# A change to a kernel

A Trainium2 kernel in raw Bass. Each change is traced through the code before it is run; then its result is given, and at the end why.

## The inputs

From the reference program:

~~~python
kernel_name = 'mk_macaron_d4_jaxref_r8_22bfd1'
~~~

The reference program's inputs, by name, type and shape:

~~~text
L0_attn_x: float32 [4, 1024, 128]
L0_attn_qkv_w: float32 [128, 384]
L0_attn_qkv_b: float32 [384]
L0_attn_out_w: float32 [128, 128]
L0_attn_out_b: float32 [128]
L0_attn_g_attn: float32 [128]
L0_attn_b_attn: float32 [128]
L0_attn_g1: float32 [128]
L0_attn_b1: float32 [128]
L0_attn_g2: float32 [128]
L0_attn_b2: float32 [128]
L0_attn_w_ctx: float32 [128, 128]
L0_attn_w_x: float32 [128, 128]
L0_attn_b_inl: float32 [128]
L0_attn_ff_w1: float32 [128, 512]
L0_attn_ff_b1: float32 [512]
L0_attn_ff_w2: float32 [512, 128]
L0_attn_ff_b2: float32 [128]
L0_ffn_w_gate: float32 [352, 128]
L0_ffn_w_up: float32 [352, 128]
L0_ffn_w_down: float32 [128, 352]
L1_attn_W_qkv: float32 [128, 384]
L1_attn_b_qkv: float32 [384]
L1_attn_W_out: float32 [128, 128]
L1_attn_b_out: float32 [128]
L1_ffn_gate_w: float32 [8, 128]
L1_ffn_gate_up_proj: float32 [8, 1024, 128]
L1_ffn_down_proj: float32 [8, 128, 512]
L2_attn_W_qkv: float32 [128, 384]
L2_attn_W_out: float32 [128, 128]
L2_ffn_shared_w1: float32 [512, 128]
L2_ffn_shared_w2: float32 [128, 512]
L2_ffn_experts_w1: float32 [8, 512, 128]
L2_ffn_experts_w2: float32 [8, 128, 512]
L2_ffn_gate_w: float32 [8, 128]
L3_attn_Wq: float32 [128, 128]
L3_attn_Wk: float32 [128, 128]
L3_attn_Wv: float32 [128, 128]
L3_attn_Wo: float32 [128, 128]
L3_ffn_w1_w: float32 [512, 128]
L3_ffn_w1_s: float32 [512]
L3_ffn_w2_w: float32 [512, 128]
L3_ffn_w2_s: float32 [512]
L3_ffn_h1_w: float32 [512, 512]
L3_ffn_h1_s: float32 [512]
L3_ffn_h2_w: float32 [512, 512]
L3_ffn_h2_s: float32 [512]
L3_ffn_w3_w: float32 [128, 512]
L3_ffn_w3_s: float32 [128]
~~~

## The kernel

This version passes the check below. Parts that the changes do not touch are left out, as marked.

~~~python
import collections
import itertools
from contextlib import ExitStack, contextmanager
import numpy as np
import concourse.bass as bass
from concourse import mybir
F32 = mybir.dt.float32
BF16 = mybir.dt.bfloat16
U32 = mybir.dt.uint32
F32R = mybir.dt.float32r
ALU = mybir.AluOpType
ACT = mybir.ActivationFunctionType
# ... lines 13 to 15 left out
TILES = BATCH * SEQ // P
CT = 4
CW = CT * P
# ... lines 19 to 27 left out
    def sem(self, name):
        s = self.counters.enter_context(self.nc.semaphore(f"{self.name}_{name}"))
        self.sems.append(s)
        return s
# ... lines 32 to 47 left out
        for before in USED:
# ... lines 49 to 52 left out
        self.eng, self.sem, self.at = eng, sem, 0
    def start(self, value):
        self.base, self.at = value, 0
# ... lines 56 to 69 left out
def lower(eng, dst, src, up):
    return eng.tensor_tensor(dst.bitcast(F32R), src, up, ALU.subtract)
# ... lines 72 to 99 left out
    def power(self, p):
        p.wait_ge(self.s_mv, 1)
        p.tensor_tensor(self.ve[:, 0:self.n], self.mv[:, 0:self.n, 1], self.g.eps[:, 0:self.n], ALU.add).then_inc(self.s_ve, 1)
        p.wait_ge(self.s_ve, 1)
        p.tensor_tensor(self.rstd[:, 0:self.n], self.ve[:, 0:self.n], self.g.mhalf[:, 0:self.n], ALU.pow).then_inc(self.s_rstd, 1)
    def normalise(self, v):
        v.wait_ge(self.s_rstd, 1)
        for k in range(self.n):
            last = v.tensor_scalar(self.xn[:, k, :], flat(tile_of(self.g.x, k)), self.mv[:, k, 0:1],
                                   self.rstd[:, k:k + 1], ALU.subtract, ALU.mult)
        last.then_inc(self.s_xn, 1)
def taken_head(g):
    head, g.head = g.head, None
    return head
class Front:
    def __init__(self, st, g):
        self.g = g
        self.head = taken_head(g)
        self.stats = st.sb("ln_stats", [P, 2, CT, 6])
        self.mv = st.sb("ln_mv", [P, 2, CT, 2])
        self.ve = st.sb("ln_ve", [P, 2, CT])
        self.rstd = st.sb("ln_rstd", [P, 2, CT])
        self.xn = st.sb("ln_xn", [P, 2, CT, P])
        self.xT = st.sb("ln_xT", [P, 2, CW])
        self.dummy = st.sb("ln_dummy", [P, 1])
        self.psT = st.ps("ln_psT")
        self.s_stats, self.s_mv, self.s_ve, self.s_rstd, self.s_xn, self.s_turned, self.s_copied = (
            st.sem(n) for n in ("ln_stats", "ln_mv", "ln_ve", "ln_rstd", "ln_xn", "ln_turned", "ln_copied"))
    def tiles(self, c):
        return self.head.xn[:, 0:CT] if c == 0 and self.head else self.xn[:, c % 2]
    def statistics(self, v, c, u):
        if c == 0 and self.head:
            v.sem_inc(self.s_stats, 1)
            v.sem_inc(self.s_mv, 1)
            return
        for k in range(CT):
            last = v.bn_stats(self.stats[:, u, k, :], flat(tile_of(self.g.x, c * CT + k)))
        last.then_inc(self.s_stats, 1)
        v.wait_ge(self.s_stats, c + 1)
        v.memset(self.dummy[:], 0.0)
        for k in range(CT):
            last = v.bn_aggr(self.mv[:, u, k, :], self.stats[:, u, k, :])
        last.then_inc(self.s_mv, 1)
    def power(self, p, c, u):
        if isinstance(c, int) and c == 0 and self.head:
            p.sem_inc(self.s_ve, 1)
            p.sem_inc(self.s_rstd, 1)
            return
        p.wait_ge(self.s_mv, c + 1)
        p.tensor_tensor(self.ve[:, u, :], self.mv[:, u, :, 1], self.g.eps[:, 0:CT], ALU.add).then_inc(self.s_ve, 1)
        p.wait_ge(self.s_ve, c + 1)
        p.tensor_tensor(self.rstd[:, u, :], self.ve[:, u, :], self.g.mhalf[:, 0:CT], ALU.pow).then_inc(self.s_rstd, 1)
    def normalise(self, v, c, u, signal=True):
        if c == 0 and self.head:
            v.sem_inc(self.s_xn, 1)
            return
        v.wait_ge(self.s_rstd, c + 1)
        v.wait_ge(self.s_turned, c + 1)
        for k in range(CT):
            last = v.tensor_scalar(self.xn[:, u, k, :], flat(tile_of(self.g.x, c * CT + k)), self.mv[:, u, k, 0:1],
                                   self.rstd[:, u, k:k + 1], ALU.subtract, ALU.mult)
        if signal:
            last.then_inc(self.s_xn, 1)
        return last
    def turn(self, pe, c, u, source=None):
        pe.wait_ge(self.s_xn, c + 1)
        pe.wait_ge(self.s_copied, c + 1)
        for k in range(CT):
            last = pe.transpose(self.psT[:, k * P:(k + 1) * P], (source[:, u] if source else self.tiles(c))[:, k, :], self.g.ident[:])
        last.then_inc(self.s_turned, 1)
    def copy(self, a, c, u, scale=1.0, bias=0.0):
        a.wait_ge(self.s_turned, c + 3)
        a.activation(self.xT[:, u, :], self.psT[:], ACT.Identity, bias=bias, scale=scale).then_inc(self.s_copied, 1)
    def ready(self, pe, c):
        pe.wait_ge(self.s_copied, c + 2)
TOPK, EXPERTS = 2, 8
GT = 8
GROUPS_T = TILES // GT
SLOTS = TILES * TOPK + EXPERTS - 1
PAIRED = TILES * TOPK
# ... lines 180 to 185 stand in the diff
        self.table = sb("route_table", [P, sum(widths)])
        ends = list(itertools.accumulate(widths))
        self.before, self.slot, self.trash, self.steps, self.lower, self.lane, self.inside, self.token = (
            self.table[:, e - w:e] for e, w in zip(ends, widths))
        self.lower = self.lower.rearrange("p (a b) -> p a b", b=8)
        self.beforeb = sb("before_bf16", [P, P], BF16)
        self.laneb = sb("lane_bf16", [P, P], BF16)
        self.slotb = sb("slot_bf16", [P, SLOTS], BF16)
        self.ones = sb("ones_bf16", [P, P], BF16)
def sparse_stage(nc, g, name, parts, w_all, w_down, gate_w, gated, lines, room, xrows, ys, loaded, prefetch=None, ahead=0):
    st = Stage(nc, name)
    took = taken_head(g)
    head = Head(st, g, ahead) if ahead else None
    r = g.routes
    shared = not gated
    halves = 2 if gated else 1
    T, E = TILES, EXPERTS
    W = E * HID
# ... lines 204 to 211 stand in the diff
    lanes = room[:, 2048:2048 + GT * P].bitcast(BF16).rearrange("p (u k n) -> p u k n", u=2, k=GT)
    cells = room[:, 3072:3072 + GT * 2 * SLOTS].bitcast(BF16).rearrange("p (u k n) -> p u k n", u=2, k=GT)
    left = room[:, 4208 + YB * P:]
    def scratch(name, *shape):
        nonlocal left
        n = int(np.prod(shape))
        if left.shape[1] < n:
            return st.sb(name, [P, *shape])[:]
        taken, left = left[:, 0:n], left[:, n:]
        dims = "abc"[:len(shape)]
        return taken.rearrange(f"p ({' '.join(dims)}) -> p {' '.join(dims)}", **dict(zip(dims, shape)))
    XT = CHUNKS if shared else 2
    xT = st.sb("xT", [P, XT, CW])[:] if shared else h
    stats = st.sb("ln_stats", [P, GROUPS_T, GT, 6])
    mv = st.sb("ln_mv", [P, GROUPS_T, GT, 2])
    ve = st.sb("ln_ve", [P, GROUPS_T, GT])
    rstd = st.sb("ln_rstd", [P, GROUPS_T, GT])
    t1, t2, ones, oq = scratch("t1", T, E), scratch("t2", T, E), scratch("ones", TOPK, T, E), scratch("oq", TOPK, T, E)
    count, inc, over, step = scratch("count", E, T), scratch("inc", E, T), scratch("over", E, T), scratch("step", SLOTS, 7)
    tops = st.sb("tops", [P, TOPK, T])
    pick = st.sb("pick", [P, T])
    diff = st.sb("diff", [P, T])
    fall = st.sb("fall", [P, T])
    share = st.sb("share", [P, T])
    weight = st.sb("weight", [P, TOPK, T])
    tot = st.sb("tot", [P, E], BF16)
    tiles_e = st.sb("tiles_e", [P, E])
    tri = st.sb("tri", [P, E, E])
    prev = st.sb("prev", [P, E])
    base = st.sb("base", [P, E])
    posf = st.sb("posf", [P, PAIRED])
    hi = st.sb("hi", [P, PAIRED])
    lo = st.sb("lo", [P, PAIRED])
    f1, f2, f3, f4 = (st.sb(f"f{i}", [P, SLOTS]) for i in range(4))
    rowi = st.sb("row_index", [P, SLOTS], U32)
    dest = st.sb("dest_index", [P, SLOTS], U32)
    woff = st.sb("woff", [P, SLOTS], U32)
    x_hi, x_lo = st.sb("x_hi", [P, 2, P]), st.sb("x_lo", [P, 2, P])
    h_all = st.sb("h_all", [P, 2, CW]) if shared else None
    bank = [st.ps(f"bank{i}") for i in range(8)]
    ps_g, ps_p, ps_t, ps_l = bank[0], bank[3], bank[4:6], bank[6]
    ps_d = [bank[1 + c % 2 if c < 4 else 1] for c in range(CHUNKS)]
    A, B, psH = (bank[0:2], (bank[2], bank[7]), bank[4:6]) if gated else (bank[4:6], None, bank[6:8])
    psX, psY = bank[3], bank[6] if gated else bank[2]
    (s_stats, s_mv, s_ve, s_rstd, s_xn, s_stored, s_turned, s_copied, s_logits, s_chain, s_fall, s_tot, s_cells, s_table,
     s_wl) = (st.sem(n) for n in (
        "stats", "mv", "ve", "rstd", "xn", "stored", "turned", "copied", "logits", "chain", "fall", "tot", "cells", "table",
        "w_loaded"))
    s_sup, s_sh, s_sdn, s_sadd = (st.sem(n) for n in ("sh_up", "sh_h", "sh_down", "sh_added"))
    s_xt, s_xhi, s_xlo, s_gate, s_up, s_silu, s_h, s_ht, s_hc, s_down, s_y = (
        st.sem(n) for n in ("x_turned", "x_hi", "x_lo", "gate", "up", "silu", "h", "h_turned", "h_copied", "down", "y"))
    s_yl = [st.sem(f"y_loaded{i}") for i in range(4)]
    s_scaled = st.sem("scaled")
    s_aside = st.sem("lanes_aside")
    OTHERS = (1, 3, 5, 7)
    s_first, s_pair, s_sum = st.sem("cells_first"), st.sem("pair"), st.sem("sum")
    s_row, s_sc = g.s_row[R], g.s_scattered
    rows0 = [g.sparse_runs % 2 * 16 * len(range(i, SLOTS, R)) for i in range(R)]
    outs0 = [g.sparse_runs * 16 * len(range(i, SLOTS, YB)) for i in range(YB)]
    g.sparse_runs += 1
    DIFF, TOTAL, PLACED = 12, 15, 27
    ROWS, DEST, WOFF, WEIGHTS = PLACED + 4, PLACED + 7, PLACED + 10, PLACED + 15
    UNITS = 4 * CHUNKS if shared else 0
    EARLY, CHOOSING, PLACING, ASIDE = ((2, 4, 6), 3, 3, 1) if shared else ((), 0, 0, 0)
    AT = 4
    BEFORE = len(EARLY) + CHOOSING + PLACING + ASIDE * (GROUPS_T * TOPK - 1)
    def group(i):
        return took.xn if i == 0 and took else xn[:, i * GT:(i + 1) * GT, :]
    with st.block() as block:
        @block.sync
        def _(sp):
            for part, t in zip(parts, (up_hi, up_lo)):
                for f in range(halves):
                    cols = slice(f * W, (f + 1) * W)
                    sp.dma_start(t[:, cols], part[:, cols]).then_inc(s_wl, 16)
            for i in range(GROUPS_T):
                sp.wait_ge(s_xn, 2 * i + 2)
                to = xrows.rearrange("(p t) n -> p t n", t=T)[:, i * GT:(i + 1) * GT, :]
                sp.dma_start(to, group(i)).then_inc(s_stored, 16)
            if prefetch:
                prefetch(sp)
            for i in range(YB):
                sp.wait_ge(s_sc[i], outs0[i] + 16 * len(range(i, SLOTS, YB)))
            sp.wait_ge(s_stored, 16 * GROUPS_T)
            for c in range(CHUNKS):
                if c >= 4:
                    sp.wait_ge(s_sum, c - 3)
                src = ys[0:YROWS, :].rearrange("(p r t) n -> p r t n", r=TOPK, t=T)[:, :, c * CT:(c + 1) * CT, :]
                for rank in range(TOPK):
                    sp.dma_start(both[:, c % 4, rank], src[:, rank]).then_inc(s_yl[c % 4], 16)
        @block.gpsimd
        def _(p):
            def power(i):
                if i == 0 and took:
                    p.sem_inc(s_ve, 1)
                    p.sem_inc(s_rstd, 1)
                    return
                p.wait_ge(s_mv, i + 1)
                p.tensor_tensor(ve[:, i, :], mv[:, i, :, 1], g.eps[:], ALU.add).then_inc(s_ve, 1)
                p.wait_ge(s_ve, i + 1)
                p.tensor_tensor(rstd[:, i, :], ve[:, i, :], g.mhalf[:], ALU.pow).then_inc(s_rstd, 1)
            for i in range(GROUPS_T):
                power(i)
            p.wait_ge(s_chain, DIFF)
            p.tensor_tensor(fall[:], g.inv_e[:, 0:1].to_broadcast([P, T]), diff[:], ALU.pow).then_inc(s_fall, 1)
            p.wait_ge(s_chain, PLACED)
            for n in range(GROUPS_T * TOPK):
                if n >= 2:
                    p.wait_ge(s_table, n - 1)
                for k in OTHERS:
                    j = n * GT + k
                    last = p.tensor_scalar(lanes[:, n % 2, k, :], r.laneb[:], lo[:, j:j + 1], None, ALU.is_equal)
                last.then_inc(s_aside, 1)
            def gather(s):
                if s >= R:
                    p.wait_ge(s_xt, s - R + 1)
                p.indirect_dma_start(xr[:, s % R, :], None, xrows, bass.IndirectOffsetOnAxis(ap=rowi[:, s:s + 1], axis=0)).then_inc(s_row[s % R], 16)
            def scatter(s):
                p.wait_ge(s_y, s + 1)
# ... lines 331 to 343 stand in the diff
        @block.tensor
        def _(pe):
            def turn(c):
                pe.wait_ge(s_xn, c + 1)
                if c >= 2:
                    pe.wait_ge(s_copied, c - 1)
                for k in range(CT):
                    mm = pe.transpose(ps_t[c % 2][:, k * P:(k + 1) * P], group(c // 2)[:, c % 2 * CT + k, :], g.ident[:])
                mm.then_inc(s_turned, 1)
            def logits(c):
                pe.wait_ge(s_copied, c + 1)
                for k in range(CT):
                    at = (c * CT + k) * E
                    mm = pe.matmul(ps_l[:, at:at + E], xT[:, c % XT, k * P:(k + 1) * P], gate_w,
                                   start=(c == 0 and k == 0), stop=(k == CT - 1), skip_group_check=True)
                mm.then_inc(s_logits, 1)
            units = iter(range(UNITS))
            def all_down(i):
                c, j = i // 4, i % 4
                pe.wait_ge(s_sh, i + 1)
                if j == 0 and c >= 2:
                    pe.wait_ge(s_sadd, c - 1 if c <= 4 else c)
                for k in range(CT):
                    mm = pe.matmul(ps_d[c][:, k * P:(k + 1) * P], h_all[:, i % 2, k * P:(k + 1) * P],
                                   w_down[:, E * HID + j * P:E * HID + (j + 1) * P], start=(j == 0 and k == 0),
                                   stop=(j == 3 and k == CT - 1), skip_group_check=True)
                mm.then_inc(s_sdn, 1)
            def always(n):
                for i in itertools.islice(units, n):
                    if i:
                        pe.wait_ge(s_sh, i)
                    c, j = i // 4, i % 4
                    pe.matmul(ps_g[:], w_all[:, j * P:(j + 1) * P], xT[:, c, :], start=True, stop=True).then_inc(s_sup, 1)
                    if i and i != BEFORE:
                        all_down(i - 1)
                    if i == UNITS - 1:
                        all_down(i)
            for sem, n in loaded:
                pe.wait_ge(sem, n)
            turn(0)
            for c in range(CHUNKS):
                if c + 1 < CHUNKS:
                    turn(c + 1)
                logits(c)
                if c in EARLY:
                    always(1)
            always(CHOOSING)
            pe.wait_ge(s_chain, TOTAL)
            pe.matmul(ps_p[:, 0:E], r.beforeb[:], tot[:], start=True, stop=True)
            pe.matmul(ps_p[:, E:2 * E], r.ones[:], tot[:], start=True, stop=True).then_inc(s_tot, 1)
            always(PLACING)
            for n in range(GROUPS_T * TOPK):
                pe.wait_ge(s_aside, n + 1)
                pe.wait_ge(s_cells, n + 1)
                for k in range(GT):
                    mm = pe.matmul(ps_p[:, 2 * E:2 * E + 2 * SLOTS], lanes[:, n % 2, k, :], cells[:, n % 2, k, :],
                                   start=(n == 0 and k == 0), stop=(n == GROUPS_T * TOPK - 1 and k == GT - 1), skip_group_check=True)
                mm.then_inc(s_table, 1)
                if n + 1 < GROUPS_T * TOPK:
                    always(ASIDE)
            if shared:
                all_down(BEFORE - 1)
            def turn_x(s):
                pe.wait_ge(s_row[s % R], rows0[s % R] + 16 * (s // R + 1))
                if s:
# ... lines 409 to 416 stand in the diff
                for half, out in ((0, A), (1, B))[:halves]:
                    mm = product(pe, out[s % 2][:], (x_hi[:, s % 2, :], x_lo[:, s % 2, :]),
                                 [t[:, half * W:(half + 1) * W][:, bass.ds(at[s], HID)] for t in (up_hi, up_lo)])
                    mm.then_inc(s_up if half == halves - 1 else s_gate, 1)
            def turn_h(s):
                pe.wait_ge(s_h, s + 1)
                if s >= 2:
                    pe.wait_ge(s_hc, s - 1)
                for j in range(4):
                    mm = pe.transpose(psH[s % 2][:, j * P:(j + 1) * P], h[:, s % 2, j * P:(j + 1) * P], g.ident[:])
                mm.then_inc(s_ht, 1)
            def down(s):
                pe.wait_ge(s_hc, s + 1)
                if s:
                    pe.wait_ge(s_y, s)
                for j in range(4):
                    mm = pe.matmul(psY[:, 0:P], hT[:, s % 2, j * P:(j + 1) * P], w_down[:, j * P:][:, bass.ds(at[s], P)],
                                   start=(j == 0), stop=(j == 3))
                mm.then_inc(s_down, 1)
# ... lines 436 to 446 stand in the diff
                if s >= 2:
                    down(s - 2)
        @block.scalar
        def _(a):
            units = iter(range(UNITS))
            def copy(c):
                a.wait_ge(s_turned, c + 1)
                if c >= XT:
                    a.wait_ge(s_logits, c - XT + 1)
                a.activation(xT[:, c % XT, :], ps_t[c % 2][:], ACT.Identity).then_inc(s_copied, 1)
            def always(n):
                for i in itertools.islice(units, n):
                    a.wait_ge(s_sup, i + 1)
                    if i >= 2:
                        a.wait_ge(s_sdn, i - 1)
                    a.activation(h_all[:, i % 2, :], ps_g[:], ACT.Silu).then_inc(s_sh, 1)
            for c in range(CHUNKS):
                copy(c)
                if c - 1 in EARLY:
                    always(1)
            always(BEFORE - len(EARLY))
            def active(s):
                if gated:
                    a.wait_ge(s_gate, s + 1)
                    if s >= 2:
                        a.wait_ge(s_h, s - 1)
                    a.activation(silu[:, s % 2, :], A[s % 2][:], ACT.Silu).then_inc(s_silu, 1)
                else:
                    a.wait_ge(s_up, s + 1)
                    if s >= 2:
                        a.wait_ge(s_ht, s - 1)
                    a.activation(h[:, s % 2, :], A[s % 2][:], ACT.Silu).then_inc(s_h, 1)
            def copy_h(s):
                a.wait_ge(s_ht, s + 1)
                if s >= 2:
                    a.wait_ge(s_down, s - 1)
                a.activation(hT[:, s % 2, :], psH[s % 2][:], ACT.Identity).then_inc(s_hc, 1)
            def take_y(s):
                a.wait_ge(s_down, s + 1)
                if s >= YB:
                    a.wait_ge(s_sc[s % YB], outs0[s % YB] + 16 * (s // YB))
                a.activation(y[:, s % YB, :], psY[:, 0:P], ACT.Identity).then_inc(s_y, 1)
            for s in range(SLOTS + 2):
                if s < SLOTS:
                    active(s)
                if gated and 1 <= s <= SLOTS:
                    copy_h(s - 1)
                always(1)
                if s >= 2:
                    take_y(s - 2)
            a.wait_ge(s_chain, WEIGHTS)
            for c in range(CHUNKS):
                a.wait_ge(s_yl[c % 4], 16 * TOPK * (c // 4 + 1))
                for k in range(CT):
                    yk = both[:, c % 4, 1, k, :]
                    last = a.activation(yk, yk, ACT.Identity, scale=weight[:, 1, c * CT + k:c * CT + k + 1])
                last.then_inc(s_scaled, 1)
        @block.vector
        def _(v):
            link = Chain(v, s_chain)
            wide = [P, T, E]
            falling = g.falling[:, 0:E].unsqueeze(1).to_broadcast(wide)
            logit = ps_l[:, 0:T * E].rearrange("p (t e) -> p t e", e=E)
            def statistics(i):
                if i == 0 and took:
                    v.sem_inc(s_stats, 1)
                    v.sem_inc(s_mv, 1)
                    return
                for k in range(GT):
                    last = v.bn_stats(stats[:, i, k, :], flat(tile_of(g.x, i * GT + k)))
                last.then_inc(s_stats, 1)
                v.wait_ge(s_stats, i + 1)
                for k in range(GT):
                    last = v.bn_aggr(mv[:, i, k, :], stats[:, i, k, :])
                last.then_inc(s_mv, 1)
            def normalise(i):
                if i == 0 and took:
                    v.sem_inc(s_xn, 2)
                    return
                v.wait_ge(s_rstd, i + 1)
# ... lines 527 to 574 left out
            for n in range(GROUPS_T * TOPK):
                if n >= 2:
                    v.wait_ge(s_table, n - 1)
                for k in range(GT):
# ... lines 579 to 581 left out
                    last = v.tensor_scalar(cells[:, n % 2, k, 0:SLOTS], r.slotb[:], hi[:, j:j + 1], float(j + 1), ALU.is_equal, ALU.mult)
                last.then_inc(s_first, 1)
                v.wait_ge(s_first, n + 1)
                v.tensor_scalar(cells[:, n % 2, :, SLOTS:2 * SLOTS], cells[:, n % 2, :, 0:SLOTS], 0.0, r.token, ALU.is_gt, ALU.mult).then_inc(s_cells, 1)
# ... lines 586 to 589 left out
            mark, token = ps_p[:, 2 * E:2 * E + SLOTS], ps_p[:, 2 * E + SLOTS:2 * E + 2 * SLOTS]
# ... lines 591 to 601 left out
            link.then(v.tensor_tensor(step[:], r.slot.unsqueeze(2).to_broadcast([P, SLOTS, 7]),
                                      prev[:, 1:E].unsqueeze(1).to_broadcast([P, SLOTS, 7]), ALU.is_ge))
            link.then(v.tensor_reduce(f1[:], step[:], AX.X, ALU.add))
            link.then(v.tensor_scalar(woff[:], f1[:], float(HID), None, ALU.mult))
# ... lines 606 to 625 left out
            for s in range(SLOTS + 1):
                if s + 1 < SLOTS:
                    halve_x(s + 1)
                if gated and s < SLOTS:
                    multiply(s)
                if not gated and s >= 1:
# ... lines 632 to 661 left out
def ffn3_stage(nc, g, name, w, parts, loaded, out=None, ahead=0):
# ... lines 663 to 681 left out
    s_up, s_silu, s_down, s_y, s_back, s_summed = (st.sem(n) for n in ("up", "silu", "down", "y", "back", "summed"))
# ... lines 683 to 910 left out
        st.sem(n) for n in ("q_up", "k_up", "v_up", "kv_added", "num", "o_turned", "out_up"))
    s_qe, s_qr, s_v, s_ke, s_kr, s_oc = (st.sem(n) for n in ("q_exp", "q_relu", "v_copied", "k_exp", "k_relu", "o_copied"))
    s_ones, s_qp, s_qd, s_kp, s_kd, s_qf, s_kf, s_cut, s_den, s_o, s_x = (
        st.sem(n) for n in ("ones", "q_parts", "q_turned", "k_parts", "k_turned", "qf", "kf", "cut", "den", "o", "x"))
# ... lines 915 to 1245 left out
        st.sem(n) for n in ("raw", "raw_down", "clear", "vec", "q", "turned", "copied", "ident", "set"))
# ... lines 1247 to 1324 left out
def ffn0_stage(nc, g, name, w_up, w_down, prefetch=None, ahead=0):
# ... lines 1326 to 1339 left out
    s_up, s_silu, s_h, s_ht, s_hc, s_dt, s_down, s_sum, s_zero = (
        st.sem(n) for n in ("up", "silu", "h", "h_turned", "h_copied", "down_tile", "down", "summed", "zeroed"))
# ... lines 1342 to 1344 left out
    with st.block() as block:
# ... lines 1346 to 1475 left out
        def _(pe):
# ... lines 1477 to 1482 left out
            def up(c, t):
                if c > last:
                    return
                f.ready(pe, c)
                pe.wait_ge(s_h, c * CT + t + 1)
                lhs = f.xT[:, c % 2, t * P:(t + 1) * P]
                pe.matmul(ps_g[t % 2][:, 0:FFN0], lhs, w_up[:, 0:FFN0], start=True, stop=True)
                pe.matmul(ps_u[t % 2][:, 0:FFN0], lhs, w_up[:, FFN0:2 * FFN0], start=True, stop=True).then_inc(s_up, 1)
# ... lines 1491 to 1509 left out
            up(0, 0)
            up(0, 1)
            turn(1)
            up(0, 2)
            up(0, 3)
            up(1, 0)
            up(1, 1)
            turn(2)
            for c in range(CHUNKS):
                up(c + 1, 2)
                up(c + 1, 3)
                up(c + 2, 0)
                up(c + 2, 1)
# ... lines 1523 to 1557 left out
        self.sem, self.names, self.per = sem, names, len(names)
# ... lines 1559 to 1607 left out
    at = 0
# ... lines 1609 to 1614 left out
def qkv_stage(nc, g, name, w, affine, q_parts, k_parts, q_sb, k_sb, values, loaded):
# ... lines 1616 to 1619 left out
    rest = st.sb("rest", [P, 2, 2, CW])
# ... lines 1621 to 1624 left out
    s_up, s_first, s_rest, s_second, s_third = ([st.sem(f"{n}_{x}") for x in "qk"] for n in ("up", "first", "rest", "second", "third"))
    s_vup, s_vout, s_once = (st.sem(n) for n in ("v_up", "v_out", "once"))
    s_stored = [st.sem(f"stored{u}") for u in range(2)]
    s_blank, s_fetched = st.sem("blank"), st.sem("fetched")
    def piece(side, j):
        return 2 - j if side else j
    with st.block() as block:
# ... lines 1632 to 1670 left out
        def _(v):
# ... lines 1672 to 1708 left out
            for c in range(CHUNKS):
# ... lines 1710 to 1714 left out
                for side, b in enumerate(("bq", "bk")):
                    v.wait_ge(s_first[side], c + 1)
                    v.scalar_tensor_tensor(rest[:, u, side, :], bank[side][:], w[b], parts[:, u, side, piece(side, 0), :],
# ... lines 1718 to 1724 left out
                for side in range(2):
                    v.wait_ge(s_second[side], c + 1)
                    v.tensor_tensor(parts[:, u, side, piece(side, 2), :], rest[:, u, side, :], parts[:, u, side, piece(side, 1), :], ALU.subtract).then_inc(s_third[side], 1)
# ... lines 1728 to 1751 left out
        def _(a):
# ... lines 1753 to 1758 left out
            for c in range(CHUNKS):
# ... lines 1760 to 1767 left out
                for side in range(2):
                    a.wait_ge(s_rest[side], c + 1)
                    a.activation(parts[:, u, side, piece(side, 1), :], rest[:, u, side, :], ACT.Copy).then_inc(s_second[side], 1)
# ... lines 1771 to 1775 left out
def core_stage(nc, g, name, causal, q_parts, k_parts, m_dram, q_sb, k_sb, values, att, weights=()):
# ... lines 1777 to 1797 left out
    units = list(itertools.product(range(PAIRED), range(TPB)))
# ... lines 1799 to 1817 left out
    def order():
        firsts = {n: [("first", n, u, i) for u in range(len(units)) for i in range(len(tiles(n, u)))] for n in range(N)}
        todo = []
        for n in range(N):
            late = firsts[n + 1][:4] if n + 1 < N else []
            early = firsts[n][4:] if n else firsts[n]
            todo += [*early, ("rows", n, 0, 0), *late[:2], ("turn", n, 0, 0), *late[2:], ("split", n, 0, 0)]
# ... lines 1825 to 1870 left out
        for n in range(N):
            seconds = itertools.product(range(N2), range(2))
            steps_done, chunks_done = itertools.count(n * N2 - lag), itertools.count(2 * n - 1)
# ... lines 1874 to 1909 left out
    place = {e: i for i, e in enumerate(events)}
# ... lines 1911 to 1913 left out
    assert all(place["first", *b[1:3], 1] < place[a] for a, b in zip(diffs[2:], diffs))
    def fetched(n):
# ... lines 1916 to 1918 left out
        st.sem(n) for n in ("first", "first_read", "row", "row_turned", "left", "neg", "m_stored", "m_loaded", "filled", "wide", "weighed", "moved",
                            "turned", "normed", "recip", "vals", "zero", "low", "k_neg"))
# ... lines 1921 to 1923 left out
    with st.block() as block:
# ... lines 1925 to 1954 left out
        def _(p):
            p.memset(vals[:], 0.0).then_inc(s_zero, 1)
            p.wait_ge(s_zero, 1)
            def turn_sign(n):
                hq = n % GROUPS
                if n >= AHEAD:
                    p.wait_ge(s_loaded[hq], fetched(n))
# ... lines 1962 to 2000 left out
        def _(pe):
# ... lines 2002 to 2018 left out
            for e, later in itertools.zip_longest(work, work[1:]):
                what, n, k, i = e
                hq = n % GROUPS
                if what == "first":
# ... lines 2023 to 2025 left out
                    if k == i == 0 and n >= AHEAD:
                        pe.wait_ge(s_loaded[hq], fetched(n))
# ... lines 2028 to 2031 left out
                elif what == "diff":
# ... lines 2033 to 2039 left out
                    if causal:
                        for part, side in itertools.product(range(2), both):
# ... lines 2042 to 2060 left out
                elif what == "second":
# ... lines 2062 to 2068 left out
                    if mask:
                        for part, side in itertools.product(range(2), both):
# ... lines 2071 to 2166 left out
def project_stage(nc, g, name, att, w_out, b_out, prefetch=None):
# ... lines 2168 to 2173 left out
    s_taken, s_turned, s_copied, s_up, s_y, s_summed = (st.sem(n) for n in ("taken", "turned", "copied", "up", "y", "summed"))
# ... lines 2175 to 2236 left out
        st.sem(n) for n in ("set", "marked", "turn_att", "c_up", "ctx_up", "out_up", "turn_z", "u_up", "turn_s", "turn_h", "f1", "f2"))
    (s_at, s_ct, s_cc, s_so, s_t0, s_tanh, s_seed, s_ht, s_sf, s_gelu) = (
        st.sem(n) for n in ("aT", "cT", "ctx", "out_seed", "t_first", "tanh", "seed", "hT", "ff_seed", "gelu"))
    (s_z, s_z2, s_zn, s_t, s_q, s_z3, s_hn, s_y, s_x) = (
        st.sem(n) for n in ("z", "z2", "zn", "t", "q", "z3", "hn", "y", "x"))
# ... lines 2242 to 2481 left out
                zz = z[:, p % 3, a]
                v.wait_ge(s_ts, at(p, a))
                v.scalar_tensor_tensor(zz, cut(D[a][:]), DT * DT, zz, ALU.mult, ALU.add).then_inc(s_z3, 1)
                v.wait_ge(s_z3, at(p, a))
                n2.statistics(v, tiles(zz), at(p, a) - 1, a)
            def hidden(p):
                for a in two:
                    n2.apply(v, tiles(z[:, p % 3, a]), tiles(zh[:, a]), at(p, a) - 1, a).then_inc(s_hn, 1)
            def finish(p, a):
                zz = z[:, p % 3, a]
                v.wait_ge(s_f2, at(p, a))
                v.tensor_tensor(zz, cut(E[a][:]), zz, ALU.add).then_inc(s_y, 1)
                v.wait_ge(s_y, at(p, a))
                xc = tile_of(g.x, (p * 2 + a) * CT, CT)
                v.tensor_tensor(xc, zz, xc, ALU.add).then_inc(s_x, 1)
            for b in rounds:
                tail, ahead = has(b - 1), has(b + 1)
                for i in range(ITERS):
                    if has(b):
                        for a in two:
                            move(b, i, a)
                            if i < ITERS - 1:
                                reach(b, i, a)
                    if i == 0:
                        if ahead:
                            measure(b + 1)
                        if has(b - 2):
                            finish(b - 2, 1)
                    if i == 1 and tail:
                        moved(b - 1, 0)
                    if i == 2 and tail:
                        moved(b - 1, 1)
                    if i == 3 and tail:
                        hidden(b - 1)
                    if b == BATCH and i == 4 and head:
                        v.wait_ge(s_x, 2)
                        head.statistics(v)
                    if b == BATCH and i == 6 and head:
                        head.normalise(v)
                    if i == 3 and ahead:
                        normal(b + 1)
                    if i == 5 and ahead:
                        attended(b + 1)
                    if i == 6 and ahead:
                        start(b + 1)
                    if i == 7 and tail:
                        finish(b - 1, 0)
class Globals:
    pass
def build(nc, d, out):
    g = Globals()
    with ExitStack() as stack:
        def sb(name, shape, dt=F32):
            return stack.enter_context(nc.sbuf_tensor(name, shape, dt))
        def sem(name):
            return stack.enter_context(nc.semaphore(name))
        g.x = sb("x", [P, TILES, P])
        g.head, g.head_turn = None, 0
        g.head_mv, g.head_ve, g.head_rstd = sb("head_mv", [P, 2, GT, 2]), sb("head_ve", [P, 2, GT]), sb("head_rstd", [P, 2, GT])
        g.head_xn = [sb("head_xn0", [P, GT, P])[:], sb("head_xn1", [P, CT, P])[:]]
        g.ident = sb("ident", [P, P])
        g.mhalf = sb("minus_half", [P, 8])
        g.eps = sb("eps", [P, 8])
        g.inv_e = sb("inverse_e", [P, 8])
        g.blocks = sb("blocks", [P, P])
        g.identb = sb("ident_bf16", [P, P], BF16)
        g.steps = sb("steps", [P, 6, P], BF16)
        g.behind = sb("behind", [P, CW])
        g.falling = sb("falling", [P, CT * 8])
        g.routes = Routes(sb)
        g.ar1 = sb("arena1", [P, 12800])
        until_layer3 = stack.enter_context(ExitStack())
        g.ar2 = until_layer3.enter_context(nc.sbuf_tensor("arena2", [P, 9224], F32))
        loaded = {}
        def loads(sp, layer, pairs):
            s = loaded[layer][0]
            for dst, src in pairs:
                sp.dma_start(dst, src).then_inc(s, 16)
            loaded[layer][1] += 16 * len(pairs)
        for layer in ("a0", "l1", "l2", "a2", "l3"):
# ... lines 2562 to 2568 stand in the diff
        expert_lines = g.ar2[:, 0:4096]
        w1_down = g.ar1[:, 8192:12288]
        w1_gate = g.ar1[:, 12288:12296]
        pairs1 = [(g.ar1[:, 8192:12288], d["m1_down"]), (w1_gate, d["m1_gate"])]
        w2_down = g.ar2[:, 4608:9216]
        w2_room = g.ar1[:, 0:6400]
        w2_gate = g.ar2[:, 9216:9224]
        w2_all = g.ar2[:, 4096:4608]
        pairs2 = [(g.ar2[:, 4608:9216], d["m2_down"]), (w2_gate, d["m2_gate"]), (w2_all, d["m2_up"][:, 8 * HID:9 * HID])]
        o3 = {}
        at = 6400
        pairs3 = []
        for n in ("f3_scale", "a3_qkv", "a3_out"):
            w = d[n].shape[1]
            o3[n] = g.ar1[:, at:at + w]
            pairs3.append((o3[n], d[n]))
            at += w
        assert at <= 12800
        o3["room"] = g.ar1[:, 0:6400]
        def parts(n, width):
            return [nc.dram_tensor(f"{n}_{half}", (P, width), F32).ap() for half in ("hi", "lo")]
        f3 = [(n, d[n].shape[1]) for n in ("f3_w1", "f3_w2", "f3_h1", "f3_h2", "f3_w3")]
        F3 = sum(w for _, w in f3)
        m1_parts, m2_parts, f3_parts = parts("m1", d["m1_up"].shape[1]), parts("m2", d["m2_up"].shape[1]), parts("f3", F3)
        weights = []
        for names, to in ((["m1_up"], m1_parts), (["m2_up"], m2_parts), ([n for n, _ in f3], f3_parts)):
            done = 0
            for n in names:
                for c in range(0, d[n].shape[1], CUT):
                    w = min(CUT, d[n].shape[1] - c)
                    weights.append((d[n][:, c:c + w], *(half[:, done + c:done + c + w] for half in to), w))
                done += d[n].shape[1]
        a2 = g.ar1[:, 6400:6400 + 6 * P]
        rope_T = g.ar1[:, 7168:7168 + 2 * SEQ]
        rope_t = g.ar1[:, 9216:9216 + 2 * SEQ // P * HD].rearrange("p (k t d) -> p k t d", k=2, d=HD)
        pairs_a2 = [(a2, d["a2"]), (rope_T, d["rope_T"]), (rope_t, d["rope_t"])]
        w_a2 = {n: a2[:, k * P:(k + 1) * P] for k, n in enumerate(("q", "qs", "k", "ks", "v", "out"))}
        tables = {"cosT": rope_T[:, 0:SEQ], "sinT": rope_T[:, SEQ:2 * SEQ], "cos": rope_t[:, 0], "sin": rope_t[:, 1]}
        w_a3 = {n: o3["a3_qkv"][:, k * P:(k + 1) * P] for k, n in enumerate("qkv")} | {"out": o3["a3_out"]}
        w0_up = g.ar2[:, 0:2 * FFN0]
        w0_down = g.ar2[:, 2 * FFN0:2 * FFN0 + 3 * P].rearrange("p (k n) -> p k n", k=3)
        at0 = 2 * FFN0 + 3 * P
        a0 = g.ar2[:, at0:at0 + 1792]
        col0 = g.ar2[:, at0 + 1792:at0 + 1808]
        row0 = g.ar2[:, at0 + 1808:at0 + 1808 + 3 * P].rearrange("p (k n) -> p k n", k=3)
        at_att = at0 + 1808 + 3 * P
        att = g.ar2[:, at_att:at_att + TILES * P].rearrange("p (t n) -> p t n", n=P)
        at1 = at_att + TILES * P
        a1 = g.ar2[:, at1:at1 + 4 * P]
        col1 = g.ar2[:, at1 + 4 * P:at1 + 4 * P + 2]
        row1 = g.ar2[:, at1 + 4 * P + 2:at1 + 6 * P + 2].rearrange("p (k n) -> p k n", k=2)
        assert at1 + 6 * P + 2 <= 9224
        pairs0 = [(a0, d["a0"]), (col0, d["a0_col"]), (row0, d["a0_row"].to_broadcast([P, 3, P])),
                  (a1, d["a1"]), (col1, d["a1_col"]), (row1, d["a1_row"].to_broadcast([P, 2, P]))]
        cut0 = {n: a0[:, k * P:(k + 1) * P] for k, n in enumerate(("q", "k", "v", "out", "ctx", "x"))}
        col = {n: col0[:, k:k + 1] for k, n in enumerate(("bq", "bk", "b_out_col", "g_attn", "b_attn", "g1", "b1", "g2", "b2", "b_inl"))}
        w_a0 = cut0 | col | {"bv": row0[:, 0], "b_out": row0[:, 1], "ff_b2": row0[:, 2], "ff1": a0[:, 6 * P:10 * P],
                             "ff2": a0[:, 10 * P:14 * P].rearrange("p (k n) -> p k n", k=4), "ff_b1": col0[:, 10:14]}
        w_a1 = {n: a1[:, k * P:(k + 1) * P] for k, n in enumerate(("q", "k", "v", "out"))}
        w_a1 |= {"bq": col1[:, 0:1], "bk": col1[:, 1:2], "bv": row1[:, 0], "b_out": row1[:, 1]}
        k_sb = g.ar1[:, 0:4096].bitcast(BF16).rearrange("p (g h t) -> p g h t", g=GROUPS, h=GH // 2)
        values = g.ar1[:, 8192:12800].rearrange("p (t h m) -> p t h m", t=TILES, h=HEADS)
        q_parts, k_parts = (nc.dram_tensor(n, (3, P, TILES * P), BF16).ap() for n in ("q_parts", "k_parts"))
        m_dram = nc.dram_tensor("maxima", (BATCH * GROUPS, 3, GH * SEQ), BF16).ap()
        xrows = nc.dram_tensor("expert_rows", (TILES * P, P), F32).ap()
        ys = nc.dram_tensor("expert_out", (YROWS + SLOTS * P, P), F32).ap()
        USED.clear()
        def later(layer, pairs):
            return lambda sp: loads(sp, layer, pairs)
        start_stage(nc, g, d, w0_up, w0_down, s_first, s_x)
        ffn0_stage(nc, g, "ffn0_first", w0_up, w0_down, later("a0", pairs0), ahead=CT)
        with nc.sbuf_tensor("queries0", [P, GROUPS, GH // 2, SEQ], BF16) as q_sb:
            qkv_stage(nc, g, "qkv0", w_a0, (w_a0["g_attn"], w_a0["b_attn"]), q_parts, k_parts, q_sb, k_sb, values, [loaded["a0"]])
            core_stage(nc, g, "core0", True, q_parts, k_parts, m_dram, q_sb, k_sb, values, att, weights)
        finish0_stage(nc, g, "finish0", att, w_a0, ahead=CT)
        ffn0_stage(nc, g, "ffn0_second", w0_up, w0_down, later("l1", pairs1), ahead=GT)
        sparse_stage(nc, g, "moe1_first", m1_parts, None, w1_down, w1_gate, True, expert_lines, w1_room, xrows, ys, [loaded["l1"]], ahead=CT)
        with nc.sbuf_tensor("queries1", [P, GROUPS, GH // 2, SEQ], BF16) as q_sb:
            qkv_stage(nc, g, "qkv1", w_a1, None, q_parts, k_parts, q_sb, k_sb, values, [loaded["a0"]])
            core_stage(nc, g, "core1", False, q_parts, k_parts, m_dram, q_sb, k_sb, values, att)
# ... lines 2649 to 2660 left out
    at = np.arange(half)
# ... lines 2662 to 2676 left out
def layout(i):
# ... lines 2678 to 2681 left out
    slot = np.arange(SLOTS, dtype=np.float32)
# ... lines 2683 to 2688 left out
    d["m1_up"] = i["L1_ffn_gate_up_proj"].transpose(2, 0, 1).reshape(P, 8, 2, HID).transpose(0, 2, 1, 3).reshape(P, -1)
# ... lines 2690 to 2714 left out
    d["f0_gate"], d["f0_up"], d["f0_down"] = (i[f"L0_ffn_w_{n}"] for n in ("gate", "up", "down"))
# ... lines 2716 to 2745 left out
~~~

## The check

Each version is built for the chip and then run in the instruction-level simulator with its race detector on. The run must end, and the outputs must be finite and agree with the reference within bounds. A version can fail by a data race, a semaphore race, a deadlock, NaN or inf, wrong values, a read of memory that it has not written, or a refusal by the build. The simulator fills memory that was never written with NaN and refuses most reads of bytes that still belong to an earlier tile. The race detector takes semaphore waits and drains, with what follows from them, as order. Queue order serves between TensorE's matmuls and transposes, except in the row-tile case below; on another engine it does not order a compute instruction's write after an earlier compute instruction's read, whatever the distance. It also counts as data races, when nothing orders them, two engines on one PSUM bank and 32-partition quadrant, reads included; two matmuls from different row tiles of one tiling mode into one bank and quadrant; and two Pool instructions in which different Q7 cores both read or both write the same 16 partitions, the cores being counted from each operand's start partition. A wait on an engine's compute instruction covers its earlier compute instructions. Most reads of SBUF or PSUM bytes last written under another tensor's name are refused, padding included.

## Change 1, to the kernel above

~~~diff
--- before.py
+++ after.py
@@ -180,6 +180,13 @@
 YROWS = P * PAIRED
 HID = 512
 ROUND = 1.5 * 2.0 ** 23
+def gathers_behind(s, gated):
+    if gated:
+        return min(SLOTS, 8 + s + 1)
+    early = 16
+    if s < early:
+        return min(12 + 2 * (s + 1), s + 24)
+    return min(SLOTS, early + 23 + (s - early + 1) * 2 // 3)
 class Routes:
     def __init__(self, sb):
         widths = (P, SLOTS, SLOTS, TILES, 64, P, EXPERTS * TILES, 1)
@@ -204,8 +211,8 @@
     up_hi, up_lo = (st.sb(f"up_{n}", [P, halves * W]) for n in ("hi", "lo"))
     xn = lines[:, 0:T * P].rearrange("p (t n) -> p t n", n=P)
     both = lines[:, 0:4 * TOPK * CW].rearrange("p (c r k n) -> p c r k n", c=4, r=TOPK, k=CT)
-    R, YB = (8, 4) if gated else (24, 4)
-    FIRST, MORE = (8, 1) if gated else (6, 2)
+    R, YB = (8, 8) if gated else (24, 8)
+    fetched = [gathers_behind(s, gated) for s in range(-1, SLOTS)]
     xr = room[:, 0:R * P].rearrange("p (r n) -> p r n", n=P) if gated else st.sb("xr", [P, R, P])[:]
     h, hT, silu = (room[:, at:at + 2 * CW].rearrange("p (u n) -> p u n", u=2) for at in (1024, 2048, 3072))
     y = room[:, 4208:4208 + YB * P].rearrange("p (u n) -> p u n", n=P)
@@ -331,13 +338,12 @@
                 p.indirect_dma_start(ys, bass.IndirectOffsetOnAxis(ap=dest[:, s:s + 1], axis=0), y[:, s % YB, :], None).then_inc(s_sc[s % YB], 16)
             p.wait_ge(s_stored, 16 * GROUPS_T)
             p.wait_ge(s_chain, ROWS)
-            rest = iter(range(FIRST, SLOTS))
-            for s in range(FIRST):
+            for s in range(fetched[0]):
                 gather(s)
             p.wait_ge(s_chain, DEST)
             for s in range(SLOTS):
                 scatter(s)
-                for n in itertools.islice(rest, min(MORE, max(0, s + R + 1 - min(FIRST + MORE * s, s + R)))):
+                for n in range(fetched[s], fetched[s + 1]):
                     gather(n)
             if head:
                 head.power(p)
@@ -409,8 +415,9 @@
                     pe.wait_ge(s_xlo, s)
                 pe.transpose(psX[:, 0:P], xr[:, s % R, :], g.ident[:]).then_inc(s_xt, 1)
             at = {}
+            def place(s):
+                at[s] = pe.value_load(woff[0:1, s:s + 1], min_val=0, max_val=7 * HID)
             def up(s):
-                at[s] = pe.value_load(woff[0:1, s:s + 1], min_val=0, max_val=7 * HID)
                 pe.wait_ge(s_xlo, s + 1)
                 if s >= 2:
                     pe.wait_ge(s_h, s - 1)
@@ -436,11 +443,13 @@
             pe.wait_ge(s_chain, WOFF)
             pe.wait_ge(s_wl, 32 * halves)
             turn_x(0)
+            place(0)
             for s in range(SLOTS + 2):
+                if s < SLOTS:
+                    up(s)
                 if s + 1 < SLOTS:
                     turn_x(s + 1)
-                if s < SLOTS:
-                    up(s)
+                    place(s + 1)
                 if 1 <= s <= SLOTS:
                     turn_h(s - 1)
                 always(1)
@@ -2562,7 +2571,7 @@
             loaded[layer] = [sem(f"loaded_{layer}"), 0]
         s_first, s_x = sem("loaded_first"), sem("loaded_x")
         g.s_row = {n: [sem(f"row{n}_{i}") for i in range(n)] for n in (8, 24)}
-        g.s_scattered = [sem(f"scattered{i}") for i in range(4)]
+        g.s_scattered = [sem(f"scattered{i}") for i in range(8)]
         g.s_wraw, g.s_wput = ([sem(f"w_{n}{i}") for i in range(2)] for n in ("raw", "put"))
         g.sparse_runs = 0
         w1_room = g.ar1[:, 0:8192]
~~~

### Trace

1. Hunks in order.
 - `gathers_behind(s, gated)` is new: a cumulative gather count.
 - `R, YB` goes from (8,4)/(24,4) to (8,8)/(24,8). `FIRST, MORE` is replaced by the list `fetched`. This touches `y`, `left`, `outs0`, `s_sc` and `both`'s final waits.
 - The Pool loop issues `fetched[0]` gathers, then `fetched[s]..fetched[s+1]` behind scatter s.
 - PE: `place(s)` takes `value_load` out of `up`.
 - PE loop: `up(s)` now precedes `turn_x(s + 1)`, and `place(s + 1)` follows it.
 - `g.s_scattered` grows from 4 to 8 semaphores.

2. Sizes. `cells` starts at 3072 and takes 16·SLOTS words; `y` starts at 4208. SLOTS = 71 fills this exactly, so TILES = 32, GROUPS_T = 4, CHUNKS = 8. BEFORE = 3+3+3+7 = 16 and UNITS = 32. These agree with SLOTS = 64+7, and they are taken as the working values.

3. Does the larger `y` overlap anything? `y` is room 4208..5232, and `left` begins at `4208 + YB * P` = 5232, so the scratch moves with it. Gated room is 8192 words, leaving 2960. Scratch needs 256+256+512+512+256·3+497 = 2801, which ends at 8033, below `w1_down` at 8192. Shared room is 6400 words, leaving 1168: `t1`, `t2` and `ones` fit (144 left), and `oq` falls to `st.sb`. Formerly 1680 words also held `oq`. The fallback returns `[P, 2, 32, 8]`, the same shape as the rearranged view. No overlap.

4. Does 2048 bytes more of SBUF fit in the shared stage? The printed globals come to about 31.8 KB, the arenas are 51200 + 36896, and the stage's tensors about 80.1 KB (`up_*` 32768, `xr` 12288, `xT` 16384, `h_all` 4096, the spilled scratch 7108, the rest small). The total is near 200,000 bytes. The Trainium skill's SBUF page gives about 208 KiB usable, 212,992 bytes. Roughly 13 KB remains for the small unprinted `Head` and padding.

5. Semaphores: 4 more. The printed globals are 5+2+32+8+4 = 51, and the sparse stage adds 39 plus a head's few. That is below the 256 on the core, of which some are reserved, for one stage; how many stages' semaphores stay allocated is left out. Four more is a small step.

6. Scatter accounting. `outs0` is `g.sparse_runs * 16 * len(range(i, SLOTS, YB))`; both kinds of run now use YB = 8, so the running totals agree. Slot 0 gets s = 0, 8, ..., 64: 9 scatters, 144. Slot 7 gets 7, ..., 63: 8 scatters, 128. `take_y(8)` waits `s_sc[0] >= outs0 + 16`, which is scatter 0; `take_y(70)` waits `s_sc[6]` for 16·8, its eight earlier uses (6..62). SP ends with `for i in range(YB)` over all eight. Can two scatters mix on one semaphore? Scatter s follows `s_y >= s + 1`, which ACT raises only after waiting for the full count of scatter s−8. One is in flight per semaphore, as the skill's DMA page asks. No semaphore race here.

7. Gather counts, gated. `fetched` = 8, 9, 10, ..., 71. Behind scatter s comes gather 8+s, waiting `s_xt >= s + 1`. The last is gather 70 behind scatter 62, and all 71 are issued once.

8. Gather counts, shared. `fetched[0]` = min(12, 23) = 12; after scatter 0 it is 14; after 10, min(34, 34) = 34; after 11, min(36, 35) = 35; after 15, 39; after 16, 39 + 2//3 = 39; after 17, 40; after 63, 39 + 32 = 71; later values are capped. The list never falls, so each gather is issued once in index order.

9. Could Pool wait for itself? `scatter(s)` needs y(s), from `down(s)` in PE trip s+2. Before it in that trip stand `up(s+2)` and `turn_x(s+3)`, so s+4 gathers must be issued before scatter s. Shared: s = 0 has 12 ≥ 4; s = 17 has 39 ≥ 21; s = 62 has 39+30 = 69 ≥ 66; s = 63 has 70 ≥ 67; s = 64 has 71. Gated: 8+s ≥ s+4. The other direction: the highest gather behind scatter s is at most s+23, waiting on `turn_x(s-1)`, which PE issued before `down(s)`. It closes.

10. Slot reuse in `xr`: gather n overwrites slot n%24 (or n%8) after `s_xt >= n - R + 1`, the completion of the transpose that read it. PE had waited for the earlier row's `s_row`, so `rows0 + 16*(s//R + 1)` stays exact. More early gathers in the shared stage land in its own `xr` tensor, after `s_stored` and `ROWS`; `rowi` is read no sooner than `ROWS`.

11. PE reorder. Trip 0: `turn_x(0)`, `place(0)`, `up(0)` waits `s_xlo >= 1`, then `turn_x(1)` waits its row and `s_xlo >= 1`. Vector's `halve_x(1)` needs `turn_x(1)`; does `up(0)` need `halve_x(1)`? No, only slot 0's halves; slot 0's call itself is on lines left out, but PE's `turn_x(1)` already needed it. Middle trip s: `up(s)` waits `s_h >= s - 1`. Gated, Vector runs `halve_x(s)` and `multiply(s-1)` in one trip, and h(s−2) comes from the trip before. Then `turn_x(s+1)` releases `halve_x(s+1)`, and `turn_h(s-1)` waits for h(s−1), whose inputs were issued a trip ago. In shared runs ACT's `active(s-1)` supplies it. Last: trip 70 has no `turn_x(71)`; trips 71 and 72 only drain. No cycle.

12. Does the reorder break a buffer hazard? `psX` is rewritten by `turn_x(s+1)` after `s_xlo >= s + 1`, as before. `x_hi[:, s%2]` is rewritten by `halve_x(s+2)`, after `turn_x(s+2)`, which now follows `up(s+1)` and hence `up(s)` in the PE queue. TensorE matmuls complete in program order by the skill's TensorE page, so the order is stronger than before. `A`, `B` and `psH` keep their waits. Shared `up(0)` on bank 4 follows `s_copied` for the last copy, which `logits` waited on.

13. `bank[2]` in shared runs: `psY` and `ps_d` for c = 1, 3. `all_down(15)` precedes the loop; later units use bank 1. The first `down(0)` follows `turn_x(3)`, whose `s_xlo >= 3` stands as before, so no wait was lost. Vector's add for c = 3 is left out.

14. `place(s)`: `woff` is covered by `pe.wait_ge(s_chain, WOFF)` before `place(0)`. `at[s]` exists before `up(s)`, since trip s−1 places it, and `down(s-2)` uses an older entry. One more live register value than before, four (s−2..s+1) instead of three. How registers are assigned is not printed, and four is small.

15. Weighing: counts, slots and waits all agree. The riskiest new access is ACT's write of `y[:, s % 8]` over bytes a scatter may still read; `a.wait_ge(s_sc[s % YB], outs0[s % YB] + 16 * (s // YB))` closes it. The residue is semaphore or register supply in left-out code. The forecast is a pass.

Verdict before the run: it passes the check (chance of passing: 85 in 100).

### Result

The version passed the check. It also gave the right result on a Trainium2 chip.

## Why change 1 passed

A near version deadlocked:

~~~text
DeadlockException: Deadlock detected!
simulate(): machine quiescent with 5 timeline(s) still parked — deadlock:
  Core 0: PL waits for ACT, ACT waits for PE, PE waits for PL.
  The program has branches, so an instruction said to be still to come may never run.
  Core 0: PL is stuck at I-41145 (RegisterMove, just before kernel.py:338): moe2_first_y (Sem202) is 61 and must be >= 62. ACT I-46276 (Activation, kernel.py:497) would add 1, but comes 1 instruction after I-46275, where ACT is stuck; 9 more instructions would add to it.
[cut]
~~~

From that version to this one:

~~~diff
--- before.py
+++ after.py
@@ -187,5 +187,5 @@
     if s < early:
         return min(12 + 2 * (s + 1), s + 24)
-    return min(SLOTS, early + 23 + (s - early + 1) * 4 // 7)
+    return min(SLOTS, early + 23 + (s - early + 1) * 2 // 3)
 class Routes:
     def __init__(self, sb):
~~~

The easiest place to break is the cycle through Pool's single program order: a scatter stands ahead of the gathers that PE still needs.

`scatter(s)` waits `s_y >= s + 1`. That needs `down(s)`, which PE reaches in trip s+2 only after `turn_x(s + 3)`. So s+4 gathers, capped at 71, must precede scatter s. The line that keeps this in shared runs from scatter 17 on is `return min(SLOTS, early + 23 + (s - early + 1) * 2 // 3)`.

The near version differs only in `4 // 7`. Before scatter 61 it has issued 39 + 45·4//7 = 39 + 25 = 64 gathers, rows 0 to 63, but `turn_x(64)` needs a 65th. PE waits for that row and `down(61)` never runs. ACT stays stuck before its Activation, and Pool waits with `moe2_first_y` at 61 of 62, as the message says. That PE's exact wait is `s_row` for row 64 is likely; the message names only the engine.

At `2 // 3` the count before scatter 61 is 39 + 30 = 69. The margin over s+4 stays positive until all 71 are out. The rule comes from the code's loop order, and the message confirms the cycle.

The trace in hindsight. The forecast was right. Step 9 decided it: its bound, "s+4 gathers must be issued before scatter s", is exactly the one the near version misses at s = 61, with 64 against 65. Its samples recount: 39 ≥ 21, 69 ≥ 66, 70 ≥ 67, and 71 before scatter 64. Step 8's list also recounts.

Steps 4, 5 and 14 rested partly on left-out allocation, and steps 11 and 13 on left-out Vector lines. The pass settles the doubts over space, semaphore and register supply for this build, and the correct run on a Trainium2 chip supports the order.

To carry over. When gathers and scatters are interleaved in one engine's program order, compute how many gathers the consumer's pipeline needs before each scatter, and compare that with the cumulative schedule over the whole loop, late trips included. A slightly slower rate can pass dozens of trips and then fall one short.
